# A change to a kernel

A Trainium2 kernel in raw Bass for eight cores. Each change is traced through the code before it is run; then its result is given, and at the end why.

## The inputs

From the reference program:

~~~python
kernel_name = 'mk_sandwich_d1_jaxref_1024_47e4a7'
def setup_inputs(seed: int = 0):
    np.random.seed(seed)
    _w = jnp.asarray
    def _L0_attn_setup():
        import jax, jax.numpy as jnp
        import numpy as np
        DIM = 1024
        HEADS = 16
        DIM_HEAD = 64
        B, S = (4, 2048)
        key = jax.random.key(seed)
        ks = jax.random.split(key, 6)
        sd = 1.0 / np.sqrt(DIM)
        return {'latents': jax.random.normal(ks[0], (B, S, DIM), dtype=jnp.float32), 'ln_gamma': jnp.ones((DIM,), dtype=jnp.float32), 'ln_beta': jnp.zeros((DIM,), dtype=jnp.float32), 'Wq': jax.random.normal(ks[1], (DIM, HEADS * DIM_HEAD), dtype=jnp.float32) * sd, 'Wk': jax.random.normal(ks[2], (DIM, HEADS * DIM_HEAD), dtype=jnp.float32) * sd, 'Wv': jax.random.normal(ks[3], (DIM, HEADS * DIM_HEAD), dtype=jnp.float32) * sd, 'Wo': jax.random.normal(ks[4], (HEADS * DIM_HEAD, DIM), dtype=jnp.float32) * sd}
    _L0_attn_in = _L0_attn_setup()
    def _L0_ffn_setup():
        import jax, jax.numpy as jnp
        import numpy as np
        DIM = 1024
        def _reference_tuple_inner(x, W_r, W_k, W_v, mu_r, mu_k):
            B, T, C = x.shape
            x_prev = jnp.concatenate([jnp.zeros((B, 1, C), x.dtype), x[:, :-1, :]], axis=1)
            xr = mu_r * x + (1.0 - mu_r) * x_prev
            xk = mu_k * x + (1.0 - mu_k) * x_prev
            r = jax.nn.sigmoid(jnp.einsum('btc,dc->btd', xr, W_r))
            k = jnp.einsum('btc,dc->btd', xk, W_k)
            k_act = jnp.square(jax.nn.relu(k))
            out = r * jnp.einsum('btc,dc->btd', k_act, W_v)
            new_state = x[:, -1, :]
            return (out, new_state)
        key = jax.random.key(seed)
        ks = jax.random.split(key, 6)
        B, T, C = (8, 2048, DIM)
        x = jax.random.normal(ks[0], (B, T, C), dtype=jnp.float32)
        s = 1.0 / np.sqrt(C)
        W_r = jax.random.uniform(ks[1], (C, C), jnp.float32, -s, s)
        W_k = jax.random.uniform(ks[2], (C, C), jnp.float32, -s, s)
        W_v = jax.random.uniform(ks[3], (C, C), jnp.float32, -s, s)
        mu_r = jax.random.uniform(ks[4], (C,), jnp.float32)
        mu_k = jax.random.uniform(ks[5], (C,), jnp.float32)
        return {'x': x, 'W_r': W_r, 'W_k': W_k, 'W_v': W_v, 'mu_r': mu_r, 'mu_k': mu_k}
    _L0_ffn_in = _L0_ffn_setup()
    _d = {
        "L0_attn_latents": _L0_attn_in["latents"],
        "L0_attn_ln_gamma": _L0_attn_in["ln_gamma"],
        "L0_attn_ln_beta": _L0_attn_in["ln_beta"],
        "L0_attn_Wq": _L0_attn_in["Wq"],
        "L0_attn_Wk": _L0_attn_in["Wk"],
        "L0_attn_Wv": _L0_attn_in["Wv"],
        "L0_attn_Wo": _L0_attn_in["Wo"],
        "L0_ffn_W_r": _L0_ffn_in["W_r"],
        "L0_ffn_W_k": _L0_ffn_in["W_k"],
        "L0_ffn_W_v": _L0_ffn_in["W_v"],
        "L0_ffn_mu_r": _L0_ffn_in["mu_r"],
        "L0_ffn_mu_k": _L0_ffn_in["mu_k"],
    }
    _x0 = _d["L0_attn_latents"]
    _d["L0_attn_latents"] = jax.random.normal(jax.random.fold_in(jax.random.key(seed), 1), (8, 4096, 1024), dtype=_x0.dtype)
    del _x0
    return _d
~~~

## The kernel

This version passes the check below. Parts that the changes do not touch are left out, as marked.

~~~python
import numpy as np
import concourse.bass as bass
import concourse.mybir as mybir
from concourse.bass_utils import run_bass_kernel_spmd
F32 = mybir.dt.float32
BF16 = mybir.dt.bfloat16
U8 = mybir.dt.uint8
AF = mybir.ActivationFunctionType
ALU = mybir.AluOpType
AX = mybir.AxisListType
EPS = 1e-5
S, D = 4096, 1024
CT = D // 128
NT = S // 128
NCH = S // 512
NP = 8
P1 = 3
P2 = NP - P1
NITEM = NP * 16
NB = NITEM * 8
NU = NITEM * 16
SC = 3
EB = 6
VLAG = 2
FB = 6
ATT_END = 8 * P1 * 16
def item_of(i):
    if i < P1 * 16:
        return i // 16, i % 16
    j = i - P1 * 16
    return P1 + (j % (2 * P2)) // 2, 2 * (j // (2 * P2)) + j % 2
TAIL_BANKS = 4
LAG_O = 13
# ... lines 34 to 112 left out
GROUPS, SLOTS = make_groups()
REAL = [x for x in GROUPS if x[0] is not None]
KIND_OF = [x[3:] for x in REAL]
G_OF = {x[3:]: x[0] for x in REAL}
TAIL = min(x[0] for x in REAL if x[1] is None)
ENDS = {}
# ... lines 119 to 121 left out
ENDS_AT = {x[3:]: x[2] for x in GROUPS if x[1] is not None}
LATE = [x for x in GROUPS if x[1] is None]
def bank_of(g):
    return 7 if g < TAIL else (g - TAIL) % TAIL_BANKS
EV_OF = []
# ... lines 127 to 131 left out
T_OF, T_KIND, T_COUNT = {}, [], []
# ... lines 133 to 137 left out
TH_AT = {}
# ... lines 139 to 188 left out
W_SEQ = []
# ... lines 190 to 205 left out
def norm_range(p):
    if p < P1:
        return 4 * p, 4 * p + 4
    return (4 * P1, 4 * P1 + 15) if p == P1 else (4 * P1 + 15, 4 * NP)
def bias_range(p):
    if p < P1:
        return p, 1
    return P1 + P2 * (p - P1), P2
def bias_of(i):
    pair, q = item_of(i)
    return pair if pair < P1 or q < 8 else pair + P2
FIN_ALL = ("fin", P1 + 1)
XS_END = [G_OF[("vb", ch, 3)] for ch in range(NCH)]
XS_END += [next(x[0] for x in REAL if x[3] == "kq" and x[4:7] == (NP - 1, ch, 1)) for ch in range(NCH)]
COST = {"sq": 0.45, "ksq": 0.45, "os": 1.1, "vs": 1.1, "B": 0.9, "C": 0.8, "C2": 1.4, "D": 0.9,
        "X": 1.05, "Y": 1.05, "Z": 0.3, "E": 0.9}
def pieces(grp):
    kind = grp[3]
    if kind == "kq":
        return [("sq", grp[7], grp[0])]
    out = []
    if kind == "k":
        out.append(("ksq", grp[4], grp[5]))
    for what in followups(grp):
        out.append(what)
        if what[0] == "C":
            out.append(("C2",) + what[1:])
    return out
DELAY = {"B": (("os", 1), 2), "C": (("B", None), 5), "C2": (("C", None), 0), "D": (("C2", None), 2),
         "E": (("vs", 1), 2)}
FIRST = {"os": "B", "C": "D", "vs": "E"}
def plan_pieces():
    plan, mixes, queue = [], [], []
    put = {}
    def may_go(what, b):
        kind, c, k = what[0:3]
        if kind in DELAY:
            (before, ec), delay = DELAY[kind]
            if put.get((before, c, k) if ec is None else (before, c, k, ec), NB * 2) + delay > b:
                return False
        i = 4 * c + k - 2
        return kind not in FIRST or i < 0 or (FIRST[kind], i // 4, i % 4) in put
    for b in range(NB + 8):
        step = (b - 9) % 8 if b >= 9 else 7
        room = 1.95 - (0.75, 1.1, 1.05, 1.05, 0.55, 0, 0, 0)[step]
        now = []
        for grp in ENDS.get(b, ()):
            if grp[0] is not None and EV_OF[grp[0]][0] == "d":
                room -= 0.75
            for what in pieces(grp):
                if what[0] in ("sq", "ksq"):
                    now.append(what)
                    room -= COST[what[0]]
                elif what[0] in ("X", "Y", "Z"):
                    mixes.append(what)
                else:
                    queue.append(what)
        for todo in (mixes, queue):
            skipped = set()
            for what in list(todo):
                if what[0] in skipped or room < 0.6 * COST[what[0]]:
                    skipped.add(what[0])
                elif what[0] in ("X", "Y", "Z") or may_go(what, b):
                    room -= COST[what[0]]
                    put[what] = b
                    todo.remove(what)
                    now.append(what)
                else:
                    skipped.add(what[0])
        plan.append(now)
    plan[-1] += mixes + queue
    return plan
PLAN = plan_pieces()
def build_nc():
    nc = bass.Bass("TRN2", target_bir_lowering=False)
    x_h = nc.dram_tensor("x", [S, D], F32, kind="ExternalInput").ap()
    w1_h = nc.dram_tensor("w1", [128, CT * 640], F32, kind="ExternalInput").ap()
    w2a_h = nc.dram_tensor("w2a", [128, CT * 512], F32, kind="ExternalInput").ap()
    w2b_h = nc.dram_tensor("w2b", [128, CT * 1920], F32, kind="ExternalInput").ap()
    wf_h = {n: nc.dram_tensor(n, [128, CT * D], F32, kind="ExternalInput").ap()
            for n in ("wo", "wr", "wk", "wv")}
    gam_h = nc.dram_tensor("gamma", [128, CT], F32, kind="ExternalInput").ap()
    bet_h = nc.dram_tensor("beta", [128, CT], F32, kind="ExternalInput").ap()
    mur_h = nc.dram_tensor("mur", [128, CT], F32, kind="ExternalInput").ap()
    muk_h = nc.dram_tensor("muk", [128, CT], F32, kind="ExternalInput").ap()
    out_h = nc.dram_tensor("out", [S, D], F32, kind="ExternalOutput").ap()
    xt_hbm = nc.dram_tensor("xt_h", [NCH * 128, CT * 512], BF16, kind="Internal").ap()
    qt_hbm = nc.dram_tensor("qt_h", [NP * 128, S], BF16, kind="Internal").ap()
    attn_hbm = nc.dram_tensor("attn_h", [D, S], BF16, kind="Internal").ap()
    xn_hbm = nc.dram_tensor("xn_h", [S, D], BF16, kind="Internal").ap()
    wf_hbm = {n: nc.dram_tensor(n + "_b", [128, CT * D], BF16, kind="Internal").ap()
              for n in ("wo", "wr", "wk", "wv")}
    def sem(name):
        return nc.alloc_semaphore(name)
    def sems(name, n):
        return [sem(f"{name}{i}") for i in range(n)]
    d_x = sems("d_x", 4)
    d_w1 = sem("d_w1")
    d_w2a = sem("d_w2a")
    d_w2b = sem("d_w2b")
    d_wc = sem("d_wc")
    d_wb = sem("d_wb")
    d_xt = sem("d_xt")
    d_xs = sems("d_xs", 2)
    d_qs = sems("d_qs", 3)
    d_q = sems("d_q", 3)
    d_at = sems("d_at", 2)
    d_at3 = sem("d_at3")
    d_wl = sems("d_wl", 2)
    d_acc = sems("d_acc", 4)
    d_x1w = sems("d_x1w", 4)
    d_xn = sems("d_xn", 2)
    d_tr = sems("d_tr", CT)
    d_out = sems("d_out", 4)
    s_const = sem("s_const")
    s_one = sem("s_one")
    s_id = sem("s_id")
    s_stat = sem("s_stat")
    s_rstd = sem("s_rstd")
# ... lines 325 to 343 left out
    s_fmm = sem("s_fmm")
    s_fev = sem("s_fev")
# ... lines 346 to 348 left out
    s_n3 = sem("s_n3")
# ... lines 350 to 354 left out
    s_mix = sem("s_mix")
    s_ksq = sem("s_ksq")
    s_a5 = sem("s_a5")
    s_r5 = sem("s_r5")
    s_n5 = sem("s_n5")
    fence = nc.alloc_sbuf_tensor("fence", [128, 212800], U8)
    base = 16512
    def at(name, cols, dtype, offset):
        return nc.alloc_sbuf_tensor_at(name, [128, cols], dtype, offset=base + offset)
    k1_sb = at("k1_sb", P1 * S, BF16, 0)
    v1_sb = at("v1_sb", NT * P1 * 128, BF16, 24576)
    k2_sb = at("k2_sb", P2 * S, BF16, 49152)
    v2_sb = at("v2_sb", NT * P2 * 128, BF16, 90112)
    w2b_sb = at("w2b_sb", CT * 1920, BF16, 131072)
    w2a_sb = at("w2a_sb", CT * 512, BF16, 161792)
    w1_sb = at("w1_sb", CT * 640, BF16, 169984)
    exp_sb = at("exp_sb", EB * 1024, BF16, 180224)
    xall_sb = at("xall_sb", NCH * CT * 512, BF16, 49152)
    x_sb = at("x_sb", 4 * D, F32, 114688)
    xa_sb = at("xa_sb", EB * D, BF16, 180224)
    xs_sb = [at("xs0_sb", CT * 512, BF16, 169984), at("xs1_sb", CT * 512, BF16, 161792)]
    at3_sb = at("at3_sb", CT * 512, BF16, 0)
    xr_sb = at("xr_sb", CT * 512, BF16, 8192)
    xk_sb = at("xk_sb", CT * 512, BF16, 16384)
    rt_sb = at("rt_sb", 4 * D, BF16, 24576)
    kact_sb = at("kact_sb", CT * 512, BF16, 32768)
    wf_sb = [at("wf0_sb", CT * D, BF16, 131072), at("wf1_sb", CT * D, BF16, 147456)]
    xnT_sb = at("xnT_sb", CT * 528, BF16, 163840)
    T_sb = [at(f"T{i}_sb", D, F32, o) for i, o in enumerate((172288, 40960, 45056, 192512 + 7168))]
    k1r_sb = at("k1r_sb", 2 * 512, BF16, 176384)
    o6 = 192512
    os_sb = at("os_sb", 512, F32, o6)
    rec_sb = at("rec_sb", 256, F32, o6 + 2048)
    attb_sb = at("attb_sb", 512, BF16, o6 + 3072)
    q_sb = at("q_sb", 3 * 512, BF16, o6 + 4096)
    qst_sb = at("qst_sb", 3 * 512, BF16, o6 + 7168)
    sq_sb = at("sq_sb", 4 * 512, BF16, o6 + 10240)
    xn_sb = [at("xn0_sb", D, BF16, o6 + 11264), at("xn1_sb", D, BF16, o6 + 14336)]
    tmp_sb = at("tmp_sb", 1024, BF16, o6 + 16384)
    ident_sb = at("ident_sb", 128, BF16, o6 + 18432)
    onesw = at("onesw", 32, BF16, o6 + 18688)
    ones_f = at("ones_f", 128, F32, o6 + 18752)
    qm_sb = at("qm_sb", 32, F32, o6 + 19264)
    rf_sb = at("rf_sb", 80, F32, o6 + 16384)
    gcol = at("gcol", CT, F32, o6 + 16704)
    bcol = at("bcol", CT, F32, o6 + 16736)
    const = at("const", 16, F32, o6 + 19392)
    msk_c, half_c, nhalf_c, ceps2_c = (const[:, 0:4], const[:, 4:9], const[:, 9:10], const[:, 10:11])
    km_sb = at("km_sb", 10, F32, o6 + 19456)
    prod_sb = at("prod_sb", 5, F32, o6 + 19520)
    root_sb = at("root_sb", 5, F32, o6 + 19552)
    bias_cols = at("bias_cols", P1 + 2 * P2, F32, o6 + 19968)
    mur_c = [at("mur_c", CT, F32, o6 + 19616), at("mur1_c", CT, F32, o6 + 19648)]
    muk_c = [at("muk_c", CT, F32, o6 + 19680), at("muk1_c", CT, F32, o6 + 19712)]
    st_sb = at("st_sb", 24, F32, o6 + 19744)
    mv_sb = at("mv_sb", 12, F32, o6 + 19840)
    ve_sb = at("ve_sb", 6, F32, o6 + 19904)
    rs_sb = at("rs_sb", 6, F32, o6 + 19936)
    st2_sb = at("st2_sb", 72, F32, 178432)
    ps = nc.alloc_psum_tensor("ps", [128, 4096], F32)
    ln = [{"st": [st2_sb[:, 36 * p + 12 * k:36 * p + 12 * k + 12] for k in range(3)],
           "mv": [mv_sb[:, 6 * p + 2 * k:6 * p + 2 * k + 2] for k in range(3)],
           "ve": [ve_sb[:, 3 * p + k:3 * p + k + 1] for k in range(3)],
           "rs": [rs_sb[:, 3 * p + k:3 * p + k + 1] for k in range(3)]} for p in range(2)]
    xnT3 = xnT_sb[:].rearrange("p (c t) -> p c t", t=528)
    def n_dma(i, k):
        return 16 * (i // k + 1)
    def bank(g, n=512):
        return ps[:, 512 * bank_of(g):512 * bank_of(g) + n]
    def x_chunk(ch, c, n0=0, n=512):
        o = (ch * CT + c) * 512 + n0
        return xall_sb[:, o:o + n]
    def k_at(p, c0, n):
        if p < P1:
            return k1_sb[:, p * S + c0:p * S + c0 + n]
        return k2_sb[:, (p - P1) * S + c0:(p - P1) * S + c0 + n]
    def v_at(p, kt, j):
        if p < P1:
            o = kt * P1 * 128 + p * 128 + 32 * j
            return v1_sb[:, o:o + 32]
        o = kt * P2 * 128 + (p - P1) * 128 + 32 * j
        return v2_sb[:, o:o + 32]
    def q_index(p, ch):
        return p * NCH + ch if p < P1 else P1 * NCH + P2 * ch + p - P1
    def m_of_q(n):
        if n < P1 * NCH:
            return 2 * n + 1
        return 2 * P1 * NCH + P2 * NCH + n - P1 * NCH
    def wait_emptied(e, g):
        who, n = EV_OF[g]
        e.wait_ge(s_fea if who == "a" else s_fev, n)
    def wait_t_free(e, n):
        if n >= 4:
            kind, c, t = T_KIND[n - 4]
            if kind == "o":
                e.wait_ge(s_xn, 4 * c + t + 1)
                e.wait_ge(d_x1w[n % 4], 16 * T_COUNT[n - 4])
            else:
                e.wait_ge(d_out[n % 4], 16 * T_COUNT[n - 4])
    def t_half(n, ec):
        return T_sb[n % 4][:, 512 * ec:512 * ec + 512]
    def qst_at(n):
        return qst_sb[:, (n % 3) * 512:(n % 3 + 1) * 512]
    def wait_qst_free(e, n):
        if n >= 3:
            e.wait_ge(d_qs[n % 3], n_dma(n - 3, 3))
            e.wait_ge(s_sq, m_of_q(n - 3) + 1)
    def run_sync(e):
        for i in range(NT):
            if i >= 4:
                e.wait_ge(s_xa, i - 3)
            e.dma_start(out=x_sb[:, (i % 4) * D:(i % 4 + 1) * D],
                        in_=x_h[i * 128:(i + 1) * 128, :]).then_inc(d_x[i % 4], 16)
        def q_load(n):
            p, q0 = item_of(2 * n)
            e.wait_ge(d_qs[n % 3], n_dma(n, 3))
            if n >= 3:
                e.wait_ge(s_sct, 32 * (n - 2))
            e.dma_start(out=q_sb[:, (n % 3) * 512:(n % 3 + 1) * 512],
                        in_=qt_hbm[p * 128:(p + 1) * 128, q0 * 256:q0 * 256 + 512]
                        ).then_inc(d_q[n % 3], 16)
        def attn_store(i):
            p, q = item_of(i)
            e.wait_ge(s_att, i + 1)
            e.dma_start(out=attn_hbm[p * 128:(p + 1) * 128, q * 256:(q + 1) * 256],
                        in_=attb_sb[:, (i % 2) * 256:(i % 2 + 1) * 256]).then_inc(d_at[i % 2], 16)
        def xs_load(n):
            if n == 0:
                e.wait_ge(s_pv, NT)
            elif n == 1:
                e.wait_ge(s_fmm, G_OF[("fin", P1 - 1)] + 1)
            else:
                e.wait_ge(s_fmm, XS_END[n - 2] + 1)
            e.wait_ge(d_xt, 16 * NCH)
            ch = n % NCH
            e.dma_start(out=xs_sb[n % 2][:], in_=xt_hbm[ch * 128:(ch + 1) * 128, :]
                        ).then_inc(d_xs[n % 2], 16)
        def at3_load(c):
            n = P1 * 16 + 2 * P2 * (c + 1)
            for s in range(2):
                e.wait_ge(d_at[s], 16 * n // 2)
            if c == 0:
                e.wait_ge(s_vs, ATT_END)
            else:
                e.wait_ge(s_fmm, G_OF[("o", c - 1, 3, 1)] + 1)
            e.dma_start(out=at3_sb[:].rearrange("p (c t) -> p c t", t=512),
                        in_=attn_hbm[:, c * 512:(c + 1) * 512].rearrange("(c p) t -> p c t", p=128)
                        ).then_inc(d_at3, 16)
        def weight_load(n):
            name, wc, buf, before = W_SEQ[n]
            if before is None:
                e.wait_ge(s_fmm, (XS_END[NCH - 1] if n == 0 else G_OF[FIN_ALL]) + 1)
                e.wait_ge(d_wb, 16 * 32)
            else:
                e.wait_ge(s_fmm, before + 1)
            for k in range(CT):
                e.dma_start(out=wf_sb[buf][:, k * D:(k + 1) * D],
                            in_=wf_hbm[name][:, k * D:(k + 1) * D]).then_inc(d_wl[buf], 16)
        def transposes(c):
            for s in range(2):
                e.wait_ge(d_xn[s], 32 * (c + 1))
            if c == 0:
                wait_emptied(e, G_OF[FIN_ALL])
            else:
                e.wait_ge(s_mix, c)
            for k in range(CT):
                e.dma_start_transpose(out=xnT_sb[:, k * 528 + 16:k * 528 + 528],
                                      in_=xn_hbm[c * 512:(c + 1) * 512, k * 128:(k + 1) * 128]
                                      ).then_inc(d_tr[k], 16)
# ... lines 524 to 528 left out
        for n, (_, _, _, before) in enumerate(W_SEQ):
# ... lines 530 to 554 left out
        rest = [n for n in range(len(W_SEQ)) if n in w_at.get(NB + 1, ())]
# ... lines 556 to 561 left out
        for s in range(4):
            e.wait_ge(d_out[s], 16 * max(T_COUNT[n] for n in range(s, len(T_KIND), 4) if T_KIND[n][0] == "v"))
    def run_scalar(e):
        e.wait_ge(s_const, 1)
        e.wait_ge(d_wc, 64)
        def rstd(i):
            e.wait_ge(s_stat, i + 1)
            sc = rs_sb[:, i % 4:i % 4 + 1]
            if i >= 4:
                e.wait_ge(s_xa, i - 3)
            e.activation(sc, mv_sb[:, 2 * (i % 4) + 1:2 * (i % 4) + 2], AF.Ln, scale=1.0 + EPS,
                         bias=ceps2_c)
            e.drain()
            e.activation(sc, sc, AF.Exp, scale=-0.5).then_inc(s_rstd, 1)
        def turned(ch, c):
            n = ch * CT + c
            e.wait_ge(s_tr, n + 1)
            e.activation(x_chunk(ch, c), ps[:, (n % 3) * 512:(n % 3 + 1) * 512], AF.Identity,
                         scale=gcol[:, c:c + 1], bias=bcol[:, c:c + 1]).then_inc(s_tev, 1)
        def key_or_query(ch, r):
            m = 2 * ch + r
            e.wait_ge(s_pq, m + 1)
            src = ps[:, (4 + r) * 512:(5 + r) * 512]
            if r == 0:
                dst = k_at(0, ch * 512, 512)
            else:
                wait_qst_free(e, ch)
                dst = qst_at(ch)
            e.activation(dst, src, AF.Copy).then_inc(s_pqe, 1)
        def value(ch, t):
            kt = 4 * ch + t
            e.wait_ge(s_pv, kt + 1)
            e.activation(v1_sb[:, kt * P1 * 128:(kt + 1) * P1 * 128],
                         ps[:, (6 + kt % 2) * 512:(6 + kt % 2) * 512 + P1 * 128],
                         AF.Copy).then_inc(s_pve, 1)
# ... lines 597 to 609 left out
        def gate(g, c, t, ec):
            if c >= 1:
                wait_emptied(e, G_OF[("v", c - 1, t, ec)])
            e.wait_ge(s_fmm, g + 1)
            e.activation(rt_sb[:, t * D + ec * 512:t * D + ec * 512 + 512], bank(g), AF.Tanh,
                         scale=0.5).then_inc(s_fea, 1)
        for u in range(NU):
# ... lines 617 to 620 left out
            elif u == 16 * (P1 * 16 + 4 * 2 * P2):
                e.wait_ge(s_bias, P1 + 2)
            if u % 2 == 0 and u >= EB:
                e.wait_ge(s_vs, (u - EB) // 2 + 1)
            e.wait_ge(s_sct, u + 1)
            k = bias_of(u // 16)
            e.activation(exp_sb[:, (u % EB) * 1024:(u % EB + 1) * 1024],
                         ps[:, (u % SC) * 1024:(u % SC + 1) * 1024], AF.Exp,
                         bias=bias_cols[:, k:k + 1], scale=0.125).then_inc(s_exp, 1)
        for u in range(NU, NU + 16):
            for g, _, _, _, c, t, ec in TH_AT.get(u, ()):
                gate(g, c, t, ec)
        for g, _, _, kind, c, *rest in LATE:
            if kind == "o":
                t, ec = rest
                n = T_OF[("o", c, t)]
                if ec == 0:
                    wait_t_free(e, n)
                e.wait_ge(s_fmm, g + 1)
                e.activation(t_half(n, ec), bank(g), AF.Copy).then_inc(s_fea, 1)
            elif kind == "r":
                gate(g, c, *rest)
            elif kind == "k":
                i = 8 * c + rest[0]
                e.wait_ge(s_ksq, i - 1)
                e.wait_ge(s_fmm, g + 1)
                e.activation(k1r_sb[:, (i % 2) * 512:(i % 2 + 1) * 512], bank(g),
                             AF.Relu).then_inc(s_fea, 1)
    def run_vector(e):
        e.memset(onesw[:], 1.0)
        e.memset(ones_f[:], 1.0)
        e.memset(half_c, 0.5)
        e.memset(nhalf_c, -0.5)
        e.memset(ceps2_c, EPS * EPS)
        e.memset(msk_c, 0.0)
        e.drain()
        for j in range(4):
            e.memset(const[32 * j:32 * j + 32, j:j + 1], 1.0 / 32.0)
        e.drain().then_inc(s_const, 1)
        def norm_column(n, count):
            e.wait_ge(s_pn, count)
            return e.reduce_max(qm_sb[:, n:n + 1], ps[:, 3 * 512:4 * 512], axis=AX.X)
        for i in range(NT + 1):
            if i < NT:
                e.wait_ge(d_x[i % 4], n_dma(i, 4))
                st = st_sb[:, 12 * (i % 2):12 * (i % 2) + 12]
                for half in range(2):
                    e.bn_stats(st[:, 6 * half:6 * half + 6],
                               x_sb[:, (i % 4) * D + half * 512:(i % 4) * D + half * 512 + 512])
                e.drain()
                e.bn_aggr(mv_sb[:, 2 * (i % 4):2 * (i % 4) + 2], st).then_inc(s_stat, 1)
            if i >= 1:
                k = i - 1
                if k >= EB:
                    e.wait_ge(s_tr, CT * ((k - EB) // 4 + 1))
                e.wait_ge(s_rstd, k + 1)
                e.tensor_scalar(xa_sb[:, (k % EB) * D:(k % EB + 1) * D],
                                x_sb[:, (k % 4) * D:(k % 4 + 1) * D],
                                mv_sb[:, 2 * (k % 4):2 * (k % 4) + 1], rs_sb[:, k % 4:k % 4 + 1],
                                ALU.subtract, ALU.mult).then_inc(s_xa, 1)
            if i in (17, 25):
                norm_column((i - 17) // 8, (i - 17) // 8 + 1).then_inc(s_pnr, 1)
        def fin_parts(p):
            n0, n1 = norm_range(p)
            e.drain()
            for j in range(4):
                op = e.tensor_scalar_mul(rf_sb[:, j:4 * (n1 - n0):4], qm_sb[:, n0:n1], msk_c[:, j:j + 1])
            op.then_inc(s_rf, 1)
        def fin_max(p, src):
            if p < P1:
                return e.reduce_max(km_sb[:, 0:2], src[:, 0:16].rearrange("p (c r) -> p r c", r=2), axis=AX.X)
            nk = P2 * NCH if p == P1 else 0
            if nk:
                e.reduce_max(km_sb[:, 0:P2], src[:, 0:nk].rearrange("p (c r) -> p r c", r=P2), axis=AX.X)
            return e.reduce_max(km_sb[:, P2:2 * P2],
                                src[:, nk:nk + 4 * P2].rearrange("p (c r) -> p r c", r=P2), axis=AX.X)
        def fin_bias(p):
            k, n = bias_range(p)
            e.drain()
            e.scalar_tensor_tensor(prod_sb[:, 0:n], km_sb[:, 0:n], 1.0 / 64.0,
                                   km_sb[:, n:2 * n], ALU.mult, ALU.mult).then_inc(s_prod, 1)
            e.wait_ge(s_root, p + 1)
            e.tensor_scalar_mul(bias_cols[:, k:k + n], root_sb[:, 0:n], -1.0).then_inc(s_bias, 1)
        norm_column(2, 3).then_inc(s_pnr, 1)
        norm_column(3, 4).then_inc(s_pnr, 1)
# ... lines 706 to 712 left out
        def emptied(grp):
# ... lines 714 to 716 left out
            if kind == "kq":
# ... lines 718 to 724 left out
                if m == 2 * P1 * NCH:
                    e.wait_ge(d_xt, 16 * NCH)
                e.wait_ge(s_fmm, g + 1)
                e.tensor_copy(dst, bank(g)).then_inc(s_fev, 1)
            elif kind in ("va", "vb"):
                ch, it = rest
                o = (4 * ch + it) * P2 * 128 + (512 if kind == "vb" else 0)
                n = P2 * 128 - 512 if kind == "vb" else 512
                e.wait_ge(s_fmm, g + 1)
                e.tensor_copy(v2_sb[:, o:o + n], bank(g, n)).then_inc(s_fev, 1)
            elif kind == "nrm":
                n = rest[0]
                e.wait_ge(s_fmm, g + 1)
                e.reduce_max(qm_sb[:, n:n + 1], bank(g), axis=AX.X).then_inc(s_fev, 1)
                for p in range(1, P1 + 2):
                    if norm_range(p)[1] == n + 1:
                        fin_parts(p)
            elif kind == "fin":
                e.wait_ge(s_fmm, g + 1)
                fin_max(rest[0], bank(g)).then_inc(s_fev, 1)
                fin_bias(rest[0])
                if rest[0] == P1 + 1:
                    e.memset(xnT3[:, :, 15:16], 0.0)
            elif kind == "k":
                c, f = rest
                i = 8 * c + f
                if i >= 2:
                    e.wait_ge(s_ksq, i - 1)
                e.wait_ge(s_fmm, g + 1)
                e.tensor_scalar_max(k1r_sb[:, (i % 2) * 512:(i % 2 + 1) * 512], bank(g),
                                    0.0).then_inc(s_fev, 1)
            else:
                c, t, ec = rest
                n = T_OF[(kind, c, t)]
                if ec == 0:
                    wait_t_free(e, n)
                if kind == "v":
                    wait_emptied(e, G_OF[("r", c, t, ec)])
                e.wait_ge(s_fmm, g + 1)
                if kind == "v":
                    e.scalar_tensor_tensor(t_half(n, ec), rt_sb[:, t * D + ec * 512:t * D + ec * 512 + 512],
                                           1.0, bank(g), ALU.add, ALU.mult).then_inc(s_fev, 1)
                else:
                    e.tensor_copy(t_half(n, ec), bank(g)).then_inc(s_fev, 1)
        def half_stats(n, ec, i, k, eps, signal):
            e.drain()
            d = ln[i % 2]
            e.bn_stats(d["st"][k][:, 6 * ec:6 * ec + 6], t_half(n, ec))
            if ec == 1:
                e.drain()
                e.bn_aggr(d["mv"][k], d["st"][k])
                e.drain()
                e.tensor_scalar_add(d["ve"][k], d["mv"][k][:, 1:2], eps).then_inc(signal, 1)
        def normed(dst, src, i, k):
            d = ln[i % 2]
            return e.tensor_scalar(dst, src, d["mv"][k][:, 0:1], d["rs"][k], ALU.subtract, ALU.mult)
        def mixed(dst, mu, c, k, signal):
            x = xnT3[:, k, 16:528]
            xp = xnT3[:, k, 15:527]
            tmp = tmp_sb[:, (k % 2) * 512:(k % 2 + 1) * 512]
            e.drain()
            e.tensor_scalar_mul(tmp, xp, mu[1][:, k:k + 1])
            e.drain()
            e.scalar_tensor_tensor(dst[:, k * 512:(k + 1) * 512], x, mu[0][:, k:k + 1], tmp,
                                   ALU.mult, ALU.add).then_inc(signal, 1)
        def behind(stage, c, k=0, *rest):
            i = 4 * c + k
            if stage == "sq":
                m, g = c, k
                p, ch, is_q = KIND_OF[g][1:4]
                src = qst_at(q_index(p, ch)) if is_q else k_at(p, ch * 512, 512)
                if m >= 2 * NCH + 4:
                    e.wait_ge(s_fmm, G_OF[("nrm", m // 4 - 1)] + 1)
                else:
                    e.wait_ge(s_pn, m // 4)
                wait_emptied(e, g)
                e.tensor_tensor(sq_sb[:, (m % 4) * 512:(m % 4 + 1) * 512], src, src,
                                ALU.mult).then_inc(s_sq, 1)
            elif stage == "ksq":
                f = k
                i = 8 * c + f
                k1 = k1r_sb[:, (i % 2) * 512:(i % 2 + 1) * 512]
                if c >= 1:
                    e.wait_ge(s_fmm, G_OF[("v", c - 1, 3, 1)] + 1)
                wait_emptied(e, G_OF[("k", c, f)])
                e.tensor_tensor(kact_sb[:, f * 512:(f + 1) * 512], k1, k1, ALU.mult).then_inc(s_ksq, 1)
            elif stage == "os":
                ec = rest[0]
                g = G_OF[("o", c, k, ec)]
                wait_emptied(e, g)
                half_stats(T_OF[("o", c, k)], ec, i, 0, EPS, s_a3)
            elif stage == "B":
                n = T_OF[("o", c, k)]
                e.wait_ge(s_r3, i + 1)
                normed(T_sb[n % 4][:], T_sb[n % 4][:], i, 0).then_inc(s_n3, 1)
            elif stage in ("C", "C2"):
                n = T_OF[("o", c, k)]
                x1 = T_sb[n % 4]
                d = ln[i % 2]
                half = 0 if stage == "C" else 1
                e.drain()
                e.wait_ge(d_acc[n % 4], 16 * T_COUNT[n])
                e.bn_stats(d["st"][1][:, 6 * half:6 * half + 6], x1[:, 512 * half:512 * half + 512])
                if half:
                    e.drain()
                    e.bn_aggr(d["mv"][1], d["st"][1])
                    e.drain()
                    e.tensor_scalar_add(d["ve"][1], d["mv"][1][:, 1:2], EPS).then_inc(s_a4, 1)
            elif stage == "D":
                x1 = T_sb[T_OF[("o", c, k)] % 4]
                if i >= 2:
                    e.wait_ge(d_xn[i % 2], n_dma(i - 2, 2))
                e.wait_ge(s_r4, i + 1)
                normed(xn_sb[i % 2][:], x1[:], i, 1).then_inc(s_xn, 1)
            elif stage == "X":
                e.wait_ge(d_tr[k], 16 * (c + 1))
                if c >= 1:
                    e.wait_ge(s_fmm, G_OF[("r", c - 1, 3, 1)] + 1)
                mixed(xr_sb, mur_c, c, k, s_xr)
            elif stage == "Y":
                if c >= 1:
                    e.wait_ge(s_fmm, G_OF[("k", c - 1, 7)] + 1)
                mixed(xk_sb, muk_c, c, k, s_xk)
            elif stage == "Z":
                e.drain()
                e.tensor_copy(xnT3[:, :, 15:16], xnT3[:, :, 527:528]).then_inc(s_mix, 1)
            elif stage == "vs":
                half_stats(T_OF[("v", c, k)], rest[0], i, 2, 4.0 * EPS, s_a5)
            else:
                n = T_OF[("v", c, k)]
                e.wait_ge(s_r5, i + 1)
                normed(T_sb[n % 4][:], T_sb[n % 4][:], i, 2).then_inc(s_n5, 1)
        def attention(i, step):
            if step == 0:
                e.wait_ge(s_vs, 8 * (i + 1))
                if i >= 1:
                    e.wait_ge(s_att, i)
                e.tensor_copy(os_sb[:], ps[:, 6 * 512:7 * 512]).then_inc(s_oev, 1)
            elif step == 1:
                e.drain()
                e.tensor_copy(rec_sb[0:64, :], os_sb[64:128, 256:512])
                e.tensor_copy(rec_sb[64:128, :], os_sb[0:64, 256:512])
                e.drain()
                e.tensor_tensor(rec_sb[:], rec_sb[:], os_sb[:, 256:512], ALU.add)
            elif step in (2, 3):
                e.drain()
                h = rec_sb[:, 128 * (step - 2):128 * (step - 1)]
                e.reciprocal(h, h)
            else:
                e.drain()
                if i >= 2:
                    e.wait_ge(d_at[i % 2], n_dma(i - 2, 2))
                e.tensor_tensor(attb_sb[:, (i % 2) * 256:(i % 2 + 1) * 256], os_sb[:, 0:256], rec_sb[:],
                                ALU.mult).then_inc(s_att, 1)
        for b in range(NB + 8):
            step = (b - 9) % 8
# ... lines 881 to 892 left out
    def run_tensor(e):
        e.wait_ge(s_const, 1)
        e.wait_ge(s_id, 1)
        def turn(ch, c):
            n = ch * CT + c
            e.wait_ge(s_xa, 4 * (ch + 1))
            if n >= 3:
                e.wait_ge(s_tev, n - 2)
            for t in range(4):
                xo = ((4 * ch + t) % EB) * D + c * 128
                mm = e.matmul(ps[:, (n % 3) * 512 + t * 128:(n % 3) * 512 + t * 128 + 128],
                              xa_sb[:, xo:xo + 128], ident_sb[:], start=True, stop=True)
            mm.then_inc(s_tr, 1)
        def key_or_query(ch, r):
            e.wait_ge(s_tev, CT * (ch + 1))
            e.wait_ge(d_w1, 32)
            if ch >= 1:
                e.wait_ge(s_pqe, 2 * ch + r - 1)
            for c in range(CT):
                mm = e.matmul(ps[:, (4 + r) * 512:(5 + r) * 512],
                              w1_sb[:, r * D + c * 128:r * D + c * 128 + 128], x_chunk(ch, c),
                              start=(c == 0), stop=(c == CT - 1))
            mm.then_inc(s_pq, 1)
        def value(ch, t):
            kt = 4 * ch + t
            if kt >= 2:
                e.wait_ge(s_pve, kt - 1)
            for c in range(CT):
                o = 2 * D + c * P1 * 128
                mm = e.matmul(ps[:, (6 + kt % 2) * 512:(6 + kt % 2) * 512 + P1 * 128],
                              x_chunk(ch, c, t * 128, 128), w1_sb[:, o:o + P1 * 128],
                              start=(c == 0), stop=(c == CT - 1))
            mm.then_inc(s_pv, 1)
        def norms(dst):
            for j in range(4):
                mm = e.matmul(dst[32 * j:32 * j + 32, :], onesw[:], sq_sb[:, j * 512:(j + 1) * 512],
                              start=True, stop=True, tile_position=(0, 32 * j))
            return mm
        def fin(dst, p):
            n0, n1 = norm_range(p)
            return e.matmul(dst[:, 0:4 * (n1 - n0)], ones_f[:], rf_sb[:, 0:4 * (n1 - n0)],
                            start=True, stop=True)
        def pre_norms(n):
            e.wait_ge(s_sq, 4 * n + 4)
            if n:
                e.wait_ge(s_pnr, n)
            norms(ps[:, 3 * 512:4 * 512]).then_inc(s_pn, 1)
# ... lines 940 to 954 left out
        def wait_ready(g):
# ... lines 956 to 963 left out
            if kind == "kq" or kind == "va":
# ... lines 965 to 968 left out
                if kind == "va":
                    e.wait_ge(d_xs[rest[0] % 2], n_dma(rest[0], 2))
                elif rest[0] >= P1:
                    n = rest[1] + NCH * rest[2]
                    e.wait_ge(d_xs[n % 2], n_dma(n, 2))
            elif kind == "nrm":
                e.wait_ge(s_sq, 4 * rest[0] + 4)
            elif kind == "fin":
                e.wait_ge(s_rf, rest[0] + 1)
            elif kind != "vb":
# ... lines 979 to 987 left out
                else:
                    e.wait_ge(s_ksq, CT * (c + 1))
        def operands(g, c, j):
            kind, *rest = KIND_OF[g]
# ... lines 992 to 1012 left out
        def filler(g, lo, hi):
# ... lines 1014 to 1016 left out
            if kind == "nrm":
                norms(bank(g)).then_inc(s_fmm, 1)
                return
            if kind == "fin":
                fin(bank(g), KIND_OF[g][1]).then_inc(s_fmm, 1)
                return
            for c in range(lo, hi):
# ... lines 1024 to 1027 left out
            if hi == CT:
                mm.then_inc(s_fmm, 1)
        def scores(u):
            i = u // 16
# ... lines 1032 to 1034 left out
            if u % 16 == 0:
                if i % 2 == 0:
                    e.wait_ge(d_q[i // 2 % 3], n_dma(i // 2, 3))
                if i == 0:
                    e.wait_ge(s_tev, CT * NCH)
                    e.wait_ge(s_pqe, 2 * NCH)
                elif i % 16 == 0 and i // 16 <= P1:
                    wait_emptied(e, G_OF[("fin", i // 16)])
            if u == 1:
                e.wait_ge(s_pnr, 5)
# ... lines 1045 to 1052 left out
        def values_and_sums(u):
# ... lines 1054 to 1056 left out
            if u == 0:
                e.wait_ge(s_pve, NT)
            elif u % 16 == 0:
                e.wait_ge(s_oev, i)
# ... lines 1061 to 1085 left out
    def run_gpsimd(e):
        e.dma_start(out=gcol[:], in_=gam_h).then_inc(d_wc, 16)
        e.dma_start(out=bcol[:], in_=bet_h).then_inc(d_wc, 16)
        e.dma_start(out=mur_c[0][:], in_=mur_h).then_inc(d_wc, 16)
        e.dma_start(out=muk_c[0][:], in_=muk_h).then_inc(d_wc, 16)
        e.dma_start(out=w1_sb[:, 0:2 * D], in_=w1_h[:, 0:2 * D]).then_inc(d_w1, 16)
        e.dma_start(out=w1_sb[:, 2 * D:], in_=w1_h[:, 2 * D:]).then_inc(d_w1, 16)
        e.memset(ident_sb[:], 1.0).then_inc(s_one, 1)
        e.wait_ge(s_one, 1)
        e.affine_select(ident_sb[:], ident_sb[:], [[-1, 128]], ALU.is_equal, 0.0, base=0,
                        channel_multiplier=1).then_inc(s_id, 1)
        def square(m, src):
            if m >= 4:
                e.wait_ge(s_pn, m // 4)
            e.tensor_tensor(sq_sb[:, (m % 4) * 512:(m % 4 + 1) * 512], src, src, ALU.mult).then_inc(s_sq, 1)
        def q_store(n, p, ch):
            e.dma_start(out=qt_hbm[p * 128:(p + 1) * 128, ch * 512:(ch + 1) * 512],
                        in_=qst_at(n)).then_inc(d_qs[n % 3], 16)
        def root(p):
            np_ = bias_range(p)[1]
            e.wait_ge(s_prod, p + 1)
            e.tensor_tensor(root_sb[:, 0:np_], prod_sb[:, 0:np_], half_c[:, 0:np_],
                            ALU.pow).then_inc(s_root, 1)
        e.wait_ge(s_const, 1)
        for m in range(2 * NCH):
            ch, r = m // 2, m % 2
            e.wait_ge(s_pqe, m + 1)
            if r == 0:
                square(m, k_at(0, ch * 512, 512))
            else:
                square(m, qst_at(ch))
                q_store(ch, 0, ch)
            if m == 2 * NCH - 5:
                e.dma_start(out=w2a_sb[:], in_=w2a_h).then_inc(d_w2a, 16)
        root(0)
        def behind(stage, c, k, *rest):
            i = 4 * c + k
            d = ln[i % 2]
            if stage == "os" and rest[0] == 1:
                e.wait_ge(s_a3, i + 1)
                e.tensor_tensor(d["rs"][0], d["ve"][0], nhalf_c, ALU.pow).then_inc(s_r3, 1)
            elif stage == "B":
                n = T_OF[("o", c, k)]
                e.wait_ge(s_n3, i + 1)
                e.dma_start(out=T_sb[n % 4][:], in_=x_h[i * 128:(i + 1) * 128, :], accum_op=ALU.add
                            ).then_inc(d_acc[n % 4], 16)
            elif stage == "C2":
                n = T_OF[("o", c, k)]
                e.wait_ge(s_a4, i + 1)
                e.tensor_tensor(d["rs"][1], d["ve"][1], nhalf_c, ALU.pow).then_inc(s_r4, 1)
                e.wait_ge(d_acc[n % 4], 16 * T_COUNT[n])
                e.dma_start(out=out_h[i * 128:(i + 1) * 128, :], in_=T_sb[n % 4][:]
                            ).then_inc(d_x1w[n % 4], 16)
            elif stage == "D":
                e.wait_ge(s_xn, i + 1)
                e.dma_start(out=xn_hbm[i * 128:(i + 1) * 128, :], in_=xn_sb[i % 2][:]
                            ).then_inc(d_xn[i % 2], 16)
            elif stage == "vs" and rest[0] == 1:
                e.wait_ge(s_a5, i + 1)
                e.tensor_tensor(d["rs"][2], d["ve"][2], nhalf_c, ALU.pow).then_inc(s_r5, 1)
            elif stage == "E":
                n, o = T_OF[("v", c, k)], T_OF[("o", c, k)]
                e.wait_ge(d_x1w[o % 4], 16 * T_COUNT[o])
                e.wait_ge(s_n5, i + 1)
                e.dma_start(out=out_h[i * 128:(i + 1) * 128, :], in_=T_sb[n % 4][:], accum_op=ALU.add
                            ).then_inc(d_out[n % 4], 16)
        def first_pass(grp):
            g, _, _, kind, *rest = grp
            if kind == "fin":
                root(rest[0])
            if kind != "kq":
                return
            p, ch, is_q, m = rest
            wait_emptied(e, g)
            if is_q:
                q_store(q_index(p, ch), p, ch)
            if m < 2 * NCH + 15:
                k = m - 2 * NCH
                e.dma_start(out=w2b_sb[:, k * D:(k + 1) * D],
                            in_=w2b_h[:, k * D:(k + 1) * D]).then_inc(d_w2b, 16)
# ... lines 1166 to 1210 left out
def kernel(**inputs):
    x, com = _prep_inputs(**inputs)
    B = x.shape[0]
    nc = build_nc()
    in_maps = [dict(com, x=np.ascontiguousarray(x[b])) for b in range(B)]
    res = run_bass_kernel_spmd(nc, in_maps, core_ids=list(range(B)))
    return np.stack([np.asarray(r["out"], dtype=np.float32) for r in res.results], axis=0)
~~~

## The check

Each version is built for the chip and then run in the instruction-level simulator with its race detector on. The run must end, and the outputs must be finite and agree with the reference within bounds. A version can fail by a data race, a semaphore race, a deadlock, NaN or inf, wrong values, a read of memory that it has not written, or a refusal by the build. The simulator fills memory that was never written with NaN and refuses most reads of bytes that still belong to an earlier tile.

## Change 1, to the kernel above

~~~diff
--- before.py
+++ after.py
@@ -217,8 +217,8 @@
 FIN_ALL = ("fin", P1 + 1)
 XS_END = [G_OF[("vb", ch, 3)] for ch in range(NCH)]
 XS_END += [next(x[0] for x in REAL if x[3] == "kq" and x[4:7] == (NP - 1, ch, 1)) for ch in range(NCH)]
-COST = {"sq": 0.45, "ksq": 0.45, "os": 1.1, "vs": 1.1, "B": 0.9, "C": 0.8, "C2": 1.4, "D": 0.9,
-        "X": 1.05, "Y": 1.05, "Z": 0.3, "E": 0.9}
+COST = {"sq": 0.45, "ksq": 0.45, "os": 1.1, "vs": 1.1, "B": 1.35, "C": 0.8, "C2": 1.4, "D": 0.9,
+        "X": 1.05, "Y": 1.05, "Z": 0.3, "E": 1.1}
 def pieces(grp):
     kind = grp[3]
     if kind == "kq":
@@ -231,7 +231,7 @@
         if what[0] == "C":
             out.append(("C2",) + what[1:])
     return out
-DELAY = {"B": (("os", 1), 2), "C": (("B", None), 5), "C2": (("C", None), 0), "D": (("C2", None), 2),
+DELAY = {"B": (("os", 1), 2), "C": (("B", None), 0), "C2": (("C", None), 0), "D": (("C2", None), 2),
          "E": (("vs", 1), 2)}
 FIRST = {"os": "B", "C": "D", "vs": "E"}
 def plan_pieces():
@@ -312,7 +312,7 @@
     d_at = sems("d_at", 2)
     d_at3 = sem("d_at3")
     d_wl = sems("d_wl", 2)
-    d_acc = sems("d_acc", 4)
+    d_xres = sem("d_xres")
     d_x1w = sems("d_x1w", 4)
     d_xn = sems("d_xn", 2)
     d_tr = sems("d_tr", CT)
@@ -368,10 +368,10 @@
     w2b_sb = at("w2b_sb", CT * 1920, BF16, 131072)
     w2a_sb = at("w2a_sb", CT * 512, BF16, 161792)
     w1_sb = at("w1_sb", CT * 640, BF16, 169984)
-    exp_sb = at("exp_sb", EB * 1024, BF16, 180224)
+    exp_sb = at("exp_sb", EB * 1024, BF16, 180480)
     xall_sb = at("xall_sb", NCH * CT * 512, BF16, 49152)
     x_sb = at("x_sb", 4 * D, F32, 114688)
-    xa_sb = at("xa_sb", EB * D, BF16, 180224)
+    xa_sb = at("xa_sb", EB * D, BF16, 180480)
     xs_sb = [at("xs0_sb", CT * 512, BF16, 169984), at("xs1_sb", CT * 512, BF16, 161792)]
     at3_sb = at("at3_sb", CT * 512, BF16, 0)
     xr_sb = at("xr_sb", CT * 512, BF16, 8192)
@@ -380,39 +380,40 @@
     kact_sb = at("kact_sb", CT * 512, BF16, 32768)
     wf_sb = [at("wf0_sb", CT * D, BF16, 131072), at("wf1_sb", CT * D, BF16, 147456)]
     xnT_sb = at("xnT_sb", CT * 528, BF16, 163840)
-    T_sb = [at(f"T{i}_sb", D, F32, o) for i, o in enumerate((172288, 40960, 45056, 192512 + 7168))]
-    k1r_sb = at("k1r_sb", 2 * 512, BF16, 176384)
-    o6 = 192512
+    T_sb = [at(f"T{i}_sb", D, F32, o) for i, o in enumerate((172288, 40960, 45056, 176384))]
+    o6 = 192768
     os_sb = at("os_sb", 512, F32, o6)
     rec_sb = at("rec_sb", 256, F32, o6 + 2048)
     attb_sb = at("attb_sb", 512, BF16, o6 + 3072)
     q_sb = at("q_sb", 3 * 512, BF16, o6 + 4096)
     qst_sb = at("qst_sb", 3 * 512, BF16, o6 + 7168)
     sq_sb = at("sq_sb", 4 * 512, BF16, o6 + 10240)
+    x3_sb = at("x3_sb", D, F32, o6 + 7168)
     xn_sb = [at("xn0_sb", D, BF16, o6 + 11264), at("xn1_sb", D, BF16, o6 + 14336)]
-    tmp_sb = at("tmp_sb", 1024, BF16, o6 + 16384)
-    ident_sb = at("ident_sb", 128, BF16, o6 + 18432)
-    onesw = at("onesw", 32, BF16, o6 + 18688)
-    ones_f = at("ones_f", 128, F32, o6 + 18752)
-    qm_sb = at("qm_sb", 32, F32, o6 + 19264)
+    tmp_sb = at("tmp_sb", 512, BF16, o6 + 16384)
     rf_sb = at("rf_sb", 80, F32, o6 + 16384)
     gcol = at("gcol", CT, F32, o6 + 16704)
     bcol = at("bcol", CT, F32, o6 + 16736)
-    const = at("const", 16, F32, o6 + 19392)
+    ident_sb = at("ident_sb", 128, BF16, o6 + 17408)
+    onesw = at("onesw", 32, BF16, o6 + 17664)
+    ones_f = at("ones_f", 128, F32, o6 + 17728)
+    qm_sb = at("qm_sb", 32, F32, o6 + 18240)
+    const = at("const", 16, F32, o6 + 18368)
     msk_c, half_c, nhalf_c, ceps2_c = (const[:, 0:4], const[:, 4:9], const[:, 9:10], const[:, 10:11])
-    km_sb = at("km_sb", 10, F32, o6 + 19456)
-    prod_sb = at("prod_sb", 5, F32, o6 + 19520)
-    root_sb = at("root_sb", 5, F32, o6 + 19552)
-    bias_cols = at("bias_cols", P1 + 2 * P2, F32, o6 + 19968)
-    mur_c = [at("mur_c", CT, F32, o6 + 19616), at("mur1_c", CT, F32, o6 + 19648)]
-    muk_c = [at("muk_c", CT, F32, o6 + 19680), at("muk1_c", CT, F32, o6 + 19712)]
-    st_sb = at("st_sb", 24, F32, o6 + 19744)
-    mv_sb = at("mv_sb", 12, F32, o6 + 19840)
-    ve_sb = at("ve_sb", 6, F32, o6 + 19904)
-    rs_sb = at("rs_sb", 6, F32, o6 + 19936)
-    st2_sb = at("st2_sb", 72, F32, 178432)
+    km_sb = at("km_sb", 10, F32, o6 + 18432)
+    prod_sb = at("prod_sb", 5, F32, o6 + 18496)
+    root_sb = at("root_sb", 5, F32, o6 + 18528)
+    bias_cols = at("bias_cols", P1 + 2 * P2, F32, o6 + 18560)
+    mur_c = [at("mur_c", CT, F32, o6 + 18624), at("mur1_c", CT, F32, o6 + 18656)]
+    muk_c = [at("muk_c", CT, F32, o6 + 18688), at("muk1_c", CT, F32, o6 + 18720)]
+    st_sb = at("st_sb", 72, F32, o6 + 18752)
+    mv_sb = at("mv_sb", 12, F32, o6 + 19040)
+    ve_sb = at("ve_sb", 6, F32, o6 + 19104)
+    rs_sb = at("rs_sb", 6, F32, o6 + 19136)
+    cc_sb = at("cc_sb", NT, F32, o6 + 19168)
+    nb_sb = at("nb_sb", 2, F32, o6 + 19296)
     ps = nc.alloc_psum_tensor("ps", [128, 4096], F32)
-    ln = [{"st": [st2_sb[:, 36 * p + 12 * k:36 * p + 12 * k + 12] for k in range(3)],
+    ln = [{"st": [st_sb[:, 36 * p + 12 * k:36 * p + 12 * k + 12] for k in range(3)],
            "mv": [mv_sb[:, 6 * p + 2 * k:6 * p + 2 * k + 2] for k in range(3)],
            "ve": [ve_sb[:, 3 * p + k:3 * p + k + 1] for k in range(3)],
            "rs": [rs_sb[:, 3 * p + k:3 * p + k + 1] for k in range(3)]} for p in range(2)]
@@ -641,10 +642,9 @@
             elif kind == "r":
                 gate(g, c, *rest)
             elif kind == "k":
-                i = 8 * c + rest[0]
-                e.wait_ge(s_ksq, i - 1)
-                e.wait_ge(s_fmm, g + 1)
-                e.activation(k1r_sb[:, (i % 2) * 512:(i % 2 + 1) * 512], bank(g),
+                f = rest[0]
+                e.wait_ge(s_fmm, max(g, G_OF[("v", c - 1, 3, 1)]) + 1)
+                e.activation(kact_sb[:, f * 512:(f + 1) * 512], bank(g),
                              AF.Relu).then_inc(s_fea, 1)
     def run_vector(e):
         e.memset(onesw[:], 1.0)
@@ -747,12 +747,10 @@
                     e.memset(xnT3[:, :, 15:16], 0.0)
             elif kind == "k":
                 c, f = rest
-                i = 8 * c + f
-                if i >= 2:
-                    e.wait_ge(s_ksq, i - 1)
+                if c >= 1:
+                    e.wait_ge(s_fmm, G_OF[("v", c - 1, 3, 1)] + 1)
                 e.wait_ge(s_fmm, g + 1)
-                e.tensor_scalar_max(k1r_sb[:, (i % 2) * 512:(i % 2 + 1) * 512], bank(g),
-                                    0.0).then_inc(s_fev, 1)
+                e.tensor_scalar_max(kact_sb[:, f * 512:(f + 1) * 512], bank(g), 0.0).then_inc(s_fev, 1)
             else:
                 c, t, ec = rest
                 n = T_OF[(kind, c, t)]
@@ -781,7 +779,7 @@
         def mixed(dst, mu, c, k, signal):
             x = xnT3[:, k, 16:528]
             xp = xnT3[:, k, 15:527]
-            tmp = tmp_sb[:, (k % 2) * 512:(k % 2 + 1) * 512]
+            tmp = tmp_sb[:]
             e.drain()
             e.tensor_scalar_mul(tmp, xp, mu[1][:, k:k + 1])
             e.drain()
@@ -801,29 +799,28 @@
                 e.tensor_tensor(sq_sb[:, (m % 4) * 512:(m % 4 + 1) * 512], src, src,
                                 ALU.mult).then_inc(s_sq, 1)
             elif stage == "ksq":
-                f = k
-                i = 8 * c + f
-                k1 = k1r_sb[:, (i % 2) * 512:(i % 2 + 1) * 512]
-                if c >= 1:
-                    e.wait_ge(s_fmm, G_OF[("v", c - 1, 3, 1)] + 1)
-                wait_emptied(e, G_OF[("k", c, f)])
-                e.tensor_tensor(kact_sb[:, f * 512:(f + 1) * 512], k1, k1, ALU.mult).then_inc(s_ksq, 1)
+                act = kact_sb[:, k * 512:(k + 1) * 512]
+                wait_emptied(e, G_OF[("k", c, k)])
+                e.tensor_tensor(act, act, act, ALU.mult).then_inc(s_ksq, 1)
             elif stage == "os":
                 ec = rest[0]
                 g = G_OF[("o", c, k, ec)]
                 wait_emptied(e, g)
                 half_stats(T_OF[("o", c, k)], ec, i, 0, EPS, s_a3)
             elif stage == "B":
-                n = T_OF[("o", c, k)]
+                t = T_sb[T_OF[("o", c, k)] % 4]
+                d = ln[i % 2]
                 e.wait_ge(s_r3, i + 1)
-                normed(T_sb[n % 4][:], T_sb[n % 4][:], i, 0).then_inc(s_n3, 1)
+                e.tensor_tensor(cc_sb[:, i:i + 1], d["mv"][0][:, 0:1], d["rs"][0], ALU.mult)
+                e.wait_ge(d_xres, 16 * (i + 1))
+                e.scalar_tensor_tensor(t[:], t[:], d["rs"][0], x3_sb[:], ALU.mult, ALU.add).then_inc(s_n3, 1)
             elif stage in ("C", "C2"):
                 n = T_OF[("o", c, k)]
                 x1 = T_sb[n % 4]
                 d = ln[i % 2]
                 half = 0 if stage == "C" else 1
                 e.drain()
-                e.wait_ge(d_acc[n % 4], 16 * T_COUNT[n])
+                e.wait_ge(s_n3, i + 1)
                 e.bn_stats(d["st"][1][:, 6 * half:6 * half + 6], x1[:, 512 * half:512 * half + 512])
                 if half:
                     e.drain()
@@ -851,9 +848,13 @@
             elif stage == "vs":
                 half_stats(T_OF[("v", c, k)], rest[0], i, 2, 4.0 * EPS, s_a5)
             else:
-                n = T_OF[("v", c, k)]
+                t = T_sb[T_OF[("v", c, k)] % 4]
+                d = ln[i % 2]
+                nb = nb_sb[:, i % 2:i % 2 + 1]
                 e.wait_ge(s_r5, i + 1)
-                normed(T_sb[n % 4][:], T_sb[n % 4][:], i, 2).then_inc(s_n5, 1)
+                e.scalar_tensor_tensor(nb, d["mv"][2][:, 0:1], d["rs"][2], cc_sb[:, i:i + 1], ALU.mult, ALU.add)
+                e.drain()
+                e.tensor_scalar(t[:], t[:], d["rs"][2], nb, ALU.mult, ALU.subtract).then_inc(s_n5, 1)
         def attention(i, step):
             if step == 0:
                 e.wait_ge(s_vs, 8 * (i + 1))
@@ -1118,6 +1119,8 @@
             if m == 2 * NCH - 5:
                 e.dma_start(out=w2a_sb[:], in_=w2a_h).then_inc(d_w2a, 16)
         root(0)
+        def x_load(i):
+            e.dma_start(out=x3_sb[:], in_=x_h[i * 128:(i + 1) * 128, :]).then_inc(d_xres, 16)
         def behind(stage, c, k, *rest):
             i = 4 * c + k
             d = ln[i % 2]
@@ -1125,15 +1128,13 @@
                 e.wait_ge(s_a3, i + 1)
                 e.tensor_tensor(d["rs"][0], d["ve"][0], nhalf_c, ALU.pow).then_inc(s_r3, 1)
             elif stage == "B":
-                n = T_OF[("o", c, k)]
-                e.wait_ge(s_n3, i + 1)
-                e.dma_start(out=T_sb[n % 4][:], in_=x_h[i * 128:(i + 1) * 128, :], accum_op=ALU.add
-                            ).then_inc(d_acc[n % 4], 16)
+                if i + 1 < NT:
+                    e.wait_ge(s_n3, i + 1)
+                    x_load(i + 1)
             elif stage == "C2":
                 n = T_OF[("o", c, k)]
                 e.wait_ge(s_a4, i + 1)
                 e.tensor_tensor(d["rs"][1], d["ve"][1], nhalf_c, ALU.pow).then_inc(s_r4, 1)
-                e.wait_ge(d_acc[n % 4], 16 * T_COUNT[n])
                 e.dma_start(out=out_h[i * 128:(i + 1) * 128, :], in_=T_sb[n % 4][:]
                             ).then_inc(d_x1w[n % 4], 16)
             elif stage == "D":
@@ -1153,6 +1154,11 @@
             g, _, _, kind, *rest = grp
             if kind == "fin":
                 root(rest[0])
+                if rest[0] == P1 + 1:
+                    wait_emptied(e, g)
+                    for n in range(NP * NCH - 3, NP * NCH):
+                        e.wait_ge(d_qs[n % 3], n_dma(n, 3))
+                    x_load(0)
             if kind != "kq":
                 return
             p, ch, is_q, m = rest
~~~

### Trace

1. Hunks in order.
- `COST`, `DELAY`: B and E cost more, C may follow B at once; this reorders `PLAN`.
- `d_acc` (4) becomes `d_xres` (1).
- `exp_sb` and `xa_sb` move to 180480; `T_sb[3]` to 176384; `k1r_sb` and `st2_sb` go; `o6` becomes 192768; `x3_sb` is new at `o6 + 7168`; `tmp_sb` halves; the small constants move; `st_sb` grows to 72; `cc_sb` and `nb_sb` are new.
- ScalarE and VectorE `k` evacuations write `kact_sb`; `ksq` squares in place.
- `mixed` uses one tmp.
- B becomes a product and a fused add of `x3_sb`; C waits on `s_n3`; E uses `nb`.
- GpSimd: `x_load`, new B, C2 without the `d_acc` wait, first load at the last `fin`.

2. Space. `T_sb[0]` is 172288 to 176384, `T_sb[3]` 176384 to 180480, `exp_sb` 180480 + 12288 = 192768 = `o6`. From `o6`: tmp 16384–17408, ident to 17664, onesw to 17728, ones_f to 18240, qm to 18368, const to 18432, km to 18472, prod 18496–18516, root 18528–18548, bias 18560–18612, mur/muk 18624–18752, st 18752–19040, mv to 19088, ve 19104–19128, rs 19136–19160, cc 19168–19296, nb to 19304. The end is 192768 + 19304 = 212072; the old end was 192512 + 20020 = 212532, inside the 212800 fence. With base 16512 the end is 228584, below 229376. There are no overlaps among the constants. `rf_sb`, `gcol` and `bcol` still lie under tmp, whose first write is in X, behind `d_tr`, behind `wait_emptied(e, G_OF[FIN_ALL])`, so the last fin matmul has read `rf_sb`.

3. Does `T_sb[3]` hit live bytes? It covers the tail of `xs0_sb` (169984–178176) and of `w1_sb` (to 180224). The first evacuation into each T waits `s_fmm` for an o group. The o groups need `at3_load`, and on TensorE matmuls complete in program order, as the Trainium skill's TensorE page states. The last `xs0_sb` use is a kq group before `FIN_ALL`; `w1_sb` is read only in the first phase. `T_sb[0]` rests on the same order. Closed by `e.wait_ge(s_fmm, g + 1)`.

4. `x3_sb` covers `o6` + 7168–11264: all of `qst_sb` and slot 0 of `sq_sb`. Who still reads these at `x_load(0)`? `wait_emptied(e, g)` for the last fin means VectorE has finished that reduction, which follows every nrm reduction and every `sq`; nrm matmuls read `sq_sb` before raising `s_fmm`. The stores out of `qst_sb`: n = 61, 62, 63 are slots 1, 2, 0, waits 16·21, 16·21, 16·22. Each is the last on its semaphore, and the full count means landed. `xn_sb[0]` starts at 11264, exactly behind. Closed.

5. The single-buffer protocol. First trip: load 0 gives `d_xres` 16; B(0) waits 16, reads `x3_sb`, raises `s_n3` to 1; GpSimd waits 1 and issues load 1. Middle, i = 17: B waits 288, and load 18 is issued after `s_n3` ≥ 18. Last, i = 31: B waits 512; `if i + 1 < NT` issues nothing. Only one load is ever in flight, so the shared semaphore cannot be met by another's increments. `FIRST["os"] = "B"` keeps B ascending in the plan.

6. Can this wait cycle? B(i) needs GpSimd to have passed B(i-1). Past the first phase, GpSimd's waits up to there are on VectorE work placed no later than B(i-1) or on GpSimd's own DMAs, provided both engines walk one plan; the loops calling `behind` on both are left out. The old B also blocked GpSimd on `s_n3` at the same place. No cycle is visible.

7. Arithmetic. Old x1 = x + (o − m)·r. The new B stores x + o·r, which is x1 + cc with cc = m·r per row. C's statistics shift by cc in the mean only, and D subtracts that mean, so `xn_sb` is unchanged. C2 stores x1 + cc to `out_h`. E: `nb` = m2·r2 + cc, then t·r2 − nb = (t − m2)·r2 − cc. The accumulate in `out_h` gives x1 plus the normed term; cc cancels. `cc_sb` has NT = 32 columns, one per i, so it survives until E. The `tensor_scalar` order is mult by scalar 1, subtract scalar 2, as needed.

8. Same-engine reads. The Trainium skill's VectorE page warns that a just-written [P,1] operand is read stale without a semaphore or an intervening op. In B, `d["mv"][0]` was written before a drain in `half_stats`, and `rs` comes across `s_r3`. The fused add does not read `cc_sb`. In E, `nb` is written, then `e.drain()`, then read. `cc_sb` in E was written many drains earlier. C waits on `s_n3` for the x1 that B wrote. All operands are SBUF starting at partition 0, so the quadrant hazard does not arise.

9. The removed `d_acc` wait in C2: what guards T before the store? `s_a4` is raised after VectorE's bn_stats of both halves, each behind `e.wait_ge(s_n3, i + 1)`, so B's write has landed. T reuse still waits `s_xn` and `d_x1w` in `wait_t_free`. No use of `d_acc`, `k1r_sb` or `st2_sb` is left in the printed code.

10. `kact_sb` written at evacuation: v matmuls of c − 1 must be done. VectorE waits `G_OF[("v", c - 1, 3, 1)] + 1`; ScalarE waits the max with g. For c = 0 the old v1 bytes below are finished, because `at3_load(0)` waits `s_vs` ≥ `ATT_END` and the o groups come before. Then `ksq` waits `wait_emptied`, squares in place element for element, and raises `s_ksq`; v waits `CT * (c + 1)`. The square of c − 1 precedes v of c − 1, so ScalarE's new write is ordered behind it too.

11. Could k(c, 0) be issued before v(c − 1, 3, 1), so that bank 7 never empties? `make_groups` is left out. The old k(c, 2) evacuation waited `s_ksq` ≥ 8c + 1, which needed ksq(c, 0) and so v(c − 1, 3, 1); only k(c, 0) and k(c, 1) could come first, by splitting k between two v groups. `gate` for r(c, 3, 1) also waits v(c − 1, 3, 1) emptied. The `W_SEQ` order is not shown, so this stays small but not closed. In the late part c − 1 must be at least 0, which a tail of last chunks gives.

12. Plan shift. VectorE's own `wait_t_free` needs D or E earlier in its program. The minimum wait from B to C drops from 5 to 0, which brings D earlier. B's threshold is 0.6·1.35 = 0.81 and E's 0.66, while the least room from the step list is 1.95 − 1.1 = 0.85, so both still fit a bare slot; an evacuation's 0.75 can defer them to another. C follows B in `now` because `put` must hold B first. Without `followups` the full plan cannot be run by hand; the slack looks larger than before for D, slightly smaller for E.

13. One tmp: `mixed` drains before the write and before the read, all on VectorE, so the next k cannot overtake.

14. Weighing. No race, wrong value or overlap follows from the printed lines. The riskiest new access is `x_load(0)` over `qst_sb` and `sq_sb`, closed by `wait_emptied(e, g)` and the three `d_qs` waits. What remains is a possible deadlock from the reshuffled plan or the unseen group order. The forecast is a pass.

Verdict before the run: it passes the check (chance of passing: 84 in 100).

### Result

The version passed the check. It also gave the right result on a Trainium2 chip.

## Why change 1 passed

A near version deadlocked:

~~~text
DeadlockException: Deadlock detected!
simulate(): machine quiescent with 5 timeline(s) still parked — deadlock:
  Core 0: PL is stuck at I-65975 (EventSemaphore, just before kernel.py:1123): d_qs2 (Sem114) is 336 and must be >= 352. Everything found on this core that adds to it has run; PL I-65967 (DMACopy, kernel.py:1103) is the last in program order.
  Core 0: ACT is stuck at I-3922 (EventSemaphore, just before kernel.py:628): s_sct (Sem161) is 976 and must be >= 977. PE I-37437 (Matmult, kernel.py:1050) would add 1, but comes 23 instructions after I-37414, where PE is stuck; 1071 more instructions would add to it.
[cut]
~~~

From that version to this one:

~~~diff
--- before.py
+++ after.py
@@ -1157,6 +1157,6 @@
                 if rest[0] == P1 + 1:
                     wait_emptied(e, g)
-                    for s in range(3):
-                        e.wait_ge(d_qs[s], n_dma(P1 * NCH + P2 * NCH - 3 + s, 3))
+                    for n in range(NP * NCH - 3, NP * NCH):
+                        e.wait_ge(d_qs[n % 3], n_dma(n, 3))
                     x_load(0)
             if kind != "kq":
~~~

The riskiest new access is `x_load(0)`: `x3_sb` (`o6 + 7168` to `o6 + 11264`) covers all of `qst_sb` and slot 0 of `sq_sb`. `wait_emptied(e, g)` on the last `fin` guards `sq_sb`. The stores out of `qst_sb` are guarded by `e.wait_ge(d_qs[n % 3], n_dma(n, 3))` for n = 61, 62, 63. Store n signals `d_qs[n % 3]`, so these waits are `d_qs1` ≥ 336, `d_qs2` ≥ 336 and `d_qs0` ≥ 352, exactly the final counts of 21, 21 and 22 stores.

The near version took the count from n = 61 + s but the semaphore from s. It asked 336 of `d_qs0`, 336 of `d_qs1` and 352 of `d_qs2`. Only 21 stores signal `d_qs2`, hence the message: `d_qs2` "is 336 and must be >= 352", with everything that adds to it already run. PL stops there for ever. ACT's wait on `s_sct` goes back to a stuck PE, likely downstream, since the rest is cut.

The near version's `d_qs0` wait was also one store short, so store 63 could still be reading slot 0 (not run, because PL stops first).

The deciding rule, from the code, is that semaphore and count must come from the same n. That a full count means the data landed is what the Trainium skill's DMA page states.

The trace in hindsight. Step 4 decided it: it paired n = 61, 62, 63 with slots 1, 2, 0 and 16·21, 16·21, 16·22, which recounts correctly and is the exact place where the near version broke. One reason in step 5 is false, though its conclusion is not harmed: `FIRST["os"] = "B"` only puts B(i-2) before os(i) and so before B(i); what keeps B(i) behind B(i-1) is the `skipped` set in `plan_pieces`, which holds back later pieces of a kind once one of that kind is passed over, given a queue filled in ascending order. Steps 6, 11 and 12 rested on left-out loops, `make_groups` and `followups`; step 11's "which a tail of last chunks gives" was a guess. The simulator pass settles those deadlock doubts for the built plan, and the chip run gave the right result too. Step 3's ordering of the o groups behind the last read of `xs0_sb` also leaned on the unprinted group order.

To carry over. When a new buffer reuses a staging ring and waits for its last stores, list the final store numbers and derive both the semaphore index and the count from each one, then compare with the total that semaphore can reach.
